# A change to a kernel

A Trainium2 kernel in raw Bass. Each change is traced through the code before it is run; then its result is given, and at the end why.

## The inputs

From the reference program:

~~~python
kernel_name = 'mk_seq_postln_d1_jaxref_r4_386a6e'
_drawn_inputs = setup_inputs
def setup_inputs(seed: int=0):
    np.random.seed(seed)
    _w = jnp.asarray
    def _L0_attn_setup():
        import jax, jax.numpy as jnp
        import numpy as np
        B, N, D = (2, 1024, 512)
        H, DH, W = (8, 128, 128)
        SCALE = 8.0
        def _l2norm(t):
            return t / jnp.maximum(jnp.linalg.norm(t, axis=-1, keepdims=True), 1e-12)
        key = jax.random.key(seed)
        ks = jax.random.split(key, 5)
        return {'x': jax.random.normal(ks[0], (B, N, D), jnp.float32), 'Wq': jax.random.normal(ks[1], (H * DH, D), jnp.float32) * 0.02, 'Wkv': jax.random.normal(ks[2], (2 * H * DH, D), jnp.float32) * 0.02, 'q_scale': jnp.ones((DH,), jnp.float32), 'k_scale': jnp.ones((DH,), jnp.float32), 'Wg': jax.random.normal(ks[3], (H, D), jnp.float32) * 0.02, 'bg': jnp.zeros((H,), jnp.float32), 'Wo': jax.random.normal(ks[4], (D, H * DH), jnp.float32) * 0.02}
    _L0_attn_in = _L0_attn_setup()
    def _L0_ffn_setup():
        import jax, jax.numpy as jnp
        import numpy as np
        B, S, DIM = (2, 512, 512)
        INTER = 256
        E = 8
        K = 2
        N_SHARED = 1
        ROUTE_SCALE = 1.0
        key = jax.random.key(seed)
        ks = jax.random.split(key, 8)
        s_in = 1.0 / np.sqrt(DIM)
        s_hid = 1.0 / np.sqrt(INTER)
        return {'x': jax.random.normal(ks[0], (B, S, DIM), dtype=jnp.float32), 'gate_w': jax.random.normal(ks[1], (E, DIM), dtype=jnp.float32) * s_in, 'w1': jax.random.normal(ks[2], (E, INTER, DIM), dtype=jnp.float32) * s_in, 'w2': jax.random.normal(ks[3], (E, DIM, INTER), dtype=jnp.float32) * s_hid, 'w3': jax.random.normal(ks[4], (E, INTER, DIM), dtype=jnp.float32) * s_in, 'ws1': jax.random.normal(ks[5], (N_SHARED * INTER, DIM), dtype=jnp.float32) * s_in, 'ws2': jax.random.normal(ks[6], (DIM, N_SHARED * INTER), dtype=jnp.float32) * s_hid, 'ws3': jax.random.normal(ks[7], (N_SHARED * INTER, DIM), dtype=jnp.float32) * s_in}
    _L0_ffn_in = _L0_ffn_setup()
    _d = {'L0_attn_x': _L0_attn_in['x'], 'L0_attn_Wq': _L0_attn_in['Wq'], 'L0_attn_Wkv': _L0_attn_in['Wkv'], 'L0_attn_q_scale': _L0_attn_in['q_scale'], 'L0_attn_k_scale': _L0_attn_in['k_scale'], 'L0_attn_Wg': _L0_attn_in['Wg'], 'L0_attn_bg': _L0_attn_in['bg'], 'L0_attn_Wo': _L0_attn_in['Wo'], 'L0_ffn_gate_w': _L0_ffn_in['gate_w'], 'L0_ffn_w1': _L0_ffn_in['w1'], 'L0_ffn_w2': _L0_ffn_in['w2'], 'L0_ffn_w3': _L0_ffn_in['w3'], 'L0_ffn_ws1': _L0_ffn_in['ws1'], 'L0_ffn_ws2': _L0_ffn_in['ws2'], 'L0_ffn_ws3': _L0_ffn_in['ws3']}
    _x0 = _d['L0_attn_x']
    _d['L0_attn_x'] = jax.random.normal(jax.random.fold_in(jax.random.key(seed), 1), (4, 1024, 512), dtype=_x0.dtype)
    del _x0
    return _d
def setup_inputs(seed=0):
    import zlib
    import numpy as np
    out = dict(_drawn_inputs(seed))
    spreads = {'L0_attn_q_scale': (1.0, 0.6), 'L0_attn_k_scale': (1.0, 0.6), 'L0_attn_bg': (0.0, 0.8)}
    factors = {'L0_attn_Wq': 2.705, 'L0_attn_Wg': 5.837}
    for name, (base, spread) in spreads.items():
        noise = np.random.default_rng([zlib.crc32(name.encode()), seed]).standard_normal(out[name].shape)
        drawn = base * np.exp(spread * noise) if base else spread * noise
        out[name] = jnp.asarray(drawn.astype(out[name].dtype))
    for name, factor in factors.items():
        out[name] = (out[name] * factor).astype(out[name].dtype)
    return out
~~~

## The kernel

This version passes the check below. Parts that the changes do not touch are left out, as marked.

~~~python
from contextlib import ExitStack
import concourse.bass as bass
from concourse import mybir
ALU = mybir.AluOpType
ACT = mybir.ActivationFunctionType
F32 = mybir.dt.float32
F32R = mybir.dt.float32r
U32 = mybir.dt.uint32
I32 = mybir.dt.int32
AX_X = mybir.AxisListType.X
P = 128
D = 512
DC = D // P
H = 8
T = 4096
NT = T // P
BLOCKS = 8
E = 8
I = 256
IC = I // P
EPS = 1e-5
BIG = 1e38
GRP = 512
HPG = GRP // P
NX = (2 * T + E * (P - 1)) // P
NX += NX % 2
S1 = 22
POOL_SPLITS = 2
NQ = NX + NT
NCOL = 3 * H * P + H
NSC = 2 * NT
def block_kernel(nc, x, xT, wqkvT, woT, wgT, bg, qs, ks, gateT, w13T, w2T, out):
    x2_d = nc.dram_tensor("x2_d", [T, D], F32, kind="Internal").ap()
    slot_d = nc.dram_tensor("slot_d", [NX * P, 2], F32, kind="Internal").ap()
    eo_d = nc.dram_tensor("eo_d", [2 * T + NX * P, D], F32, kind="Internal").ap()
    z_d = nc.dram_tensor("z_d", [T, D], F32, kind="Internal").ap()
    with ExitStack() as ctx:
        def sem(name):
            return ctx.enter_context(nc.semaphore(name))
        def sbuf(stack, name, shape, dt=F32):
            return stack.enter_context(nc.sbuf_tensor(name, shape, dt))
        bank = [ctx.enter_context(nc.psum_tensor(f"bank{i}", [P, GRP], F32)) for i in range(8)]
        psA, psS, psT, psO, psY = bank[0:2], bank[2:4], bank[4:6], bank[6], bank[7]
# ... lines 44 to 57 left out
        sa = ExitStack()
# ... lines 59 to 68 left out
        qks = sbuf(sa, "qks", [P, 1])
# ... lines 70 to 73 left out
        xt = sbuf(sa, "xt", [P, 2, DC, P])
        xh = sbuf(sa, "xh", [P, 2, DC, P], F32R)
        xl = sbuf(sa, "xl", [P, 2, DC, P], F32R)
        xr = sbuf(sa, "xr", [P, 2, D])
        sq = sbuf(sa, "sq", [P, GRP])
        ssum = sbuf(sa, "ssum", [P, HPG])
        ssmax = sbuf(sa, "ssmax", [P, HPG])
        rnorm = sbuf(sa, "rnorm", [P, HPG])
        qkn = sbuf(sa, "qkn", [P, 4, GRP])
        qT = sbuf(sa, "qT", [P, H, P])
        kT = sbuf(sa, "kT", [P, 2, H, P])
        vv = sbuf(sa, "vv", [P, 2, H, P])
        pp = sbuf(sa, "pp", [P, H, 2 * P])
        mx = sbuf(sa, "mx", [P, H])
        nmx = sbuf(sa, "nmx", [P, H])
        esum = sbuf(sa, "esum", [P, H])
        zb = sbuf(sa, "zb", [P, H])
        ez = sbuf(sa, "ez", [P, H])
        gden = sbuf(sa, "gden", [P, H])
        gs = sbuf(sa, "gs", [P, H])
        pT = sbuf(sa, "pT", [P, HPG, 2 * P])
        oh = sbuf(sa, "oh", [P, H, P], F32R)
        ol = sbuf(sa, "ol", [P, H, P], F32R)
        x2h = sbuf(sa, "x2h", [P, DC, P], F32R)
        x2l = sbuf(sa, "x2l", [P, DC, P], F32R)
        stage = [pp[:, :, :].rearrange("p h (a c) -> p (h a c)", c=GRP // 2).rearrange("p (c n) -> p c n", n=GRP),
                 kT[:, :, :, :].rearrange("p s h d -> p (s h d)").rearrange("p (c n) -> p c n", n=GRP)]
        stage += [passing[:, i, :, :] for i in range(4)]
        sa.close()
        sb = ExitStack()
        s3 = ExitStack()
        ga = sbuf(s3, "ga", [P, 2, 2, D])
        gb = sbuf(s3, "gb", [P, 2, 2, D])
        zl = sbuf(s3, "zl", [P, 2, 2, D])
        oo = sbuf(s3, "oo", [P, 2, D])
        ve2 = sbuf(s3, "ve2", [P, 2])
# ... lines 110 to 151 left out
        kv_clear = sem("kv_clear")
# ... lines 153 to 157 left out
        qks_s = sem("qks_s")
# ... lines 159 to 163 left out
        sq_s = sem("sq_s")
        ss_s = sem("ss_s")
        ssmax_s = sem("ssmax_s")
        rn_s = sem("rn_s")
        scaled = sem("scaled")
        z_read = sem("z_read")
        ez_s = sem("ez_s")
        v_s = sem("v_s")
        tr_s = sem("tr_s")
        trev = sem("trev")
        sim_s = sem("sim_s")
        mask_s = sem("mask_s")
        masked = sem("masked")
        nmx_s = sem("nmx_s")
        exp_s = sem("exp_s")
        gden_s = sem("gden_s")
        gs_s = sem("gs_s")
        pn_s = sem("pn_s")
        pt_s = sem("pt_s")
# ... lines 183 to 187 left out
        res_s = sem("res_s")
# ... lines 189 to 247 left out
        PROJ = ["q0", "k0", "q1", "k1", "v0", "v1", "v2"]
        QKV_COLS = {"q0": 0, "k0": H * P, "q1": GRP, "k1": H * P + GRP, "v0": 2 * H * P, "v1": 2 * H * P + GRP,
                    "v2": 2 * H * P + GRP + GRP // 2}
        QKV_WIDTH = {"v1": GRP // 2, "v2": GRP // 2 + H}
        PROJ_QK = ["q0", "k0", "q1", "k1"]
        W_LOADS = ["q0", "k0", "q1", "k1", "v0", "v1"]
        def projected(s, name):
            return 7 * s + PROJ.index(name) + 1
        NW = 8
        def in_steps(eng, step):
            for s in range(4):
                step(s, s % 2)
            with eng.Fori(2, NT // 2) as i:
                step(2 * i, 0, middle=True)
                step(2 * i + 1, 1, middle=True)
            step(NT, 0)
            step(NT + 1, 1)
            step(NT + 2, 0)
        def settled(eng):
            eng.sem_inc(turns[eng.engine], 1)
        def stages(s, middle):
            return (middle or s < NT), (middle or 1 <= s <= NT), (middle or 2 <= s <= NT + 1), (middle or s >= 3)
        def kind(q):
            return None if q < 0 or q >= NQ else "ex" if S1 <= q < S1 + NX else "sh"
        def row(q, q0):
            return q - S1 if kind(q0) == "ex" else q if q0 < S1 else q - NX
        def shape_of(q):
            return ([kind(q + k) for k in range(-4, 4)], min(q, 8), q < 2 * E, q < 2 * E - 2,
                    max(-12, q - S1) if q < S1 else 0, max(0, min(q - S1 - NX, 5)))
        def taken(q, q0):
            return (res_s2 if kind(q0) == "sh" else wres_s), row(q, q0) + 1
        def stored(q, q0):
            return (eo_out if kind(q0) == "sh" else exo_out)[q0 % 2], 8 * (row(q, q0) - q0 % 2) + 16
# ... lines 281 to 295 left out
        PAIRS = NT // 2
        FIRST = S1 + NX
        LATER = range(NQ - FIRST - 1, PAIRS + 2)
        SLOT_BANK = 4 + (S1 - 3) % 2
        M_STEP = 19
        ZS_PARTS = ((0, 4), (4, NT - S1))
        def z_of(c, c0):
            return zl[:, c0 % 2, :, :] if c0 < S1 // 2 else zs[:, 2 * c0 - S1:2 * c0 - S1 + 2, :]
        def combining(q0):
            return FIRST + 1 <= q0 < NQ
        def phase_a_over(eng):
            eng.wait_ge(lg_read, NT)
            for q in x2_out:
                eng.wait_ge(q, 16 * NT // 2)
# ... lines 310 to 321 left out
            def weights(e, n, part):
                if part == 0 and not (isinstance(n, int) and n == 0):
                    sp.wait_ge(f_lo, n)
                    settled(sp)
                c = slice(part * DC // 2, (part + 1) * DC // 2)
                src = w13T[bass.ds(e, 1), :, :].rearrange("a (c p) n -> p (a c) n", p=P)
                sp.dma_start(fs[:, c, :], src[:, c, :]).then_inc(fs_in, 16)
            def load(q, q0):
                sp.dma_start(bx[:, q0 % 2, :], x2_d[bass.ds(row(q, q0) * P, P), :]).then_inc(bx_in[q0 % 2], 16)
            def load_residual(q, q0):
                if q0 >= 2:
                    sp.wait_ge(*stored(q - 2, q0 - 2))
                    settled(sp)
                sp.dma_start(eo[:, q0 % 2, :], x2_d[bass.ds(row(q, q0) * P, P), :]).then_inc(res_in[q0 % 2], 16)
# ... lines 336 to 438 left out
        def _(pool):
            def split_x(s, par, first=False):
                pool.wait_ge(xt_in[par], 8 * (s - par) + 16)
                if not first:
                    pool.wait_ge(proj, 7 * (s - 1))
                settled(pool)
                pool.tensor_copy(xh[:, par, :, :], xt[:, par, :, :]).then_inc(x_hi, 1)
                pool.wait_ge(x_hi, s + 1)
                pool.tensor_tensor(xl[:, par, :, :], xt[:, par, :, :], xh[:, par, :, :].bitcast(F32), ALU.subtract)\
                    .then_inc(x_lo, 1)
# ... lines 449 to 474 left out
            def routing_constants():
# ... lines 476 to 479 left out
                pool.iota(rev[:, :, :], pattern=[[0, NT], [-1, E]], base=E, channel_multiplier=0,
                          allow_small_or_imprecise_dtypes=True).then_inc(b_const, 1)
                pool.iota(jx[:, :, :], pattern=[[1, NX], [0, E]], base=0, channel_multiplier=0,
                          allow_small_or_imprecise_dtypes=True).then_inc(b_const, 1)
                pool.wait_ge(b_const, 5)
                pool.affine_select(out=tri[:, :], in_=tri[:, :], compare_op=ALU.is_ge, fill=0.0, base=-1,
                                   pattern=[[1, P]], channel_multiplier=-1).then_inc(b_const, 1)
                pool.memset(carry[:, :, 0:1], 0.0).then_inc(b_const, 1)
            def power(n, first=False):
                pool.wait_ge(ssmax_s, n + 1)
                if not first:
                    pool.wait_ge(scaled, n)
                pool.tensor_tensor(rnorm[:, :], ssmax[:, :], nhalf[:, :], ALU.pow).then_inc(rn_s, 1)
            def normalise(u, g):
                pool.wait_ge(gs_s, 2 * u + g + 1)
                pool.wait_ge(exp_s, 2 * u + g + 1)
                pool.tensor_tensor(pp[:, g * HPG:(g + 1) * HPG, :], pp[:, g * HPG:(g + 1) * HPG, :],
                                   gs[:, g * HPG:(g + 1) * HPG].unsqueeze(2).to_broadcast([P, HPG, 2 * P]),
                                   ALU.mult).then_inc(pn_s, 1)
            def step(s, par, middle=False):
                proj_on, attn_on, out_on, route_on = stages(s, middle)
                if proj_on:
                    power(4 * s, first=(not middle and s == 0))
                if attn_on:
                    normalise(s - 1, 0)
                if out_on:
                    pool.wait_ge(ve_s, s - 1)
                    pool.tensor_tensor(rstd[:, :], vareps[:, :], nhalf[:, 0:1], ALU.pow).then_inc(rstd_s, 1)
                if proj_on:
                    power(4 * s + 1)
                    power(4 * s + 2)
                if attn_on:
                    normalise(s - 1, 1)
                if proj_on:
                    power(4 * s + 3)
                if middle or s + 1 < NT:
                    split_x(s + 1, 1 - par, first=(not middle and s == 0))
                if not middle and s == NT:
                    routing_constants()
            in_steps(pool, step)
            phase_a_over(pool)
            def scatter_records():
                pool.wait_ge(tok_zero, 16)
                pool.wait_ge(slots_s, 1)
                for i in range(NT):
                    for k in range(2):
                        pool.indirect_dma_start(out=slot_d,
                                                out_offset=bass.IndirectOffsetOnAxis(slot_u[:, k, i:i + 1], 0),
                                                in_=rec[:, i, k, :], in_offset=None).then_inc(scat, 16)
            def gather(q, q0):
                par = q0 % 2
                pool.wait_ge(tx_s, q - 1)
                settled(pool)
                pool.tensor_copy(idxc[:, par, :], idx_u[:, bass.ds(row(q, q0), 1)]).then_inc(idxc_s, 1)
                pool.wait_ge(idxc_s, row(q, q0) + 1)
                settled(pool)
                pool.indirect_dma_start(out=bx[:, par, :], out_offset=None, in_=x2_d,
                                        in_offset=bass.IndirectOffsetOnAxis(idxc[:, par, :], 0)).then_inc(bxg_in[par], 16)
            def scatter_results(q, q0):
                par = q0 % 2
                if q0 >= S1 + 2:
                    pool.wait_ge(*stored(q - 2, q0 - 2))
                    settled(pool)
                pool.tensor_copy(dstc[:, par, :], dst_u[:, bass.ds(row(q, q0), 1)]).then_inc(dstc_s, 1)
                pool.wait_ge(*taken(q, q0))
                settled(pool)
                pool.wait_ge(dstc_s, row(q, q0) + 1)
                settled(pool)
                pool.indirect_dma_start(out=eo_d, out_offset=bass.IndirectOffsetOnAxis(dstc[:, par, :], 0),
                                        in_=eo[:, par, :], in_offset=None).then_inc(exo_out[par], 16)
            def combine(c, c0):
                if 1 <= c0 <= PAIRS:
                    if c0 >= 3:
                        pool.wait_ge(o_s, 2 * c - 4)
                        settled(pool)
                    pool.wait_ge(fve, c)
                    pool.tensor_tensor(rs2[:, 1 - c0 % 2, :], ve2[:, :], nhalf[:, 0:2], ALU.pow).then_inc(frs, 1)
# ... lines 557 to 578 left out
        def _(act):
            act.dma_start(wgs[:, 0, :, :], wgT.rearrange("(c p) n -> p c n", p=P)).then_inc(wg_in, 16)
            act.dma_start(wgs[:, 1, :, :], gateT.rearrange("(c p) n -> p c n", p=P)).then_inc(wg_in, 16)
            act.dma_start(bgb[:, :], bg.partition_broadcast(P)).then_inc(small_in, 16)
            act.dma_start(qks[:, :], qs.rearrange("(p a) -> p a", a=1)).then_inc(small_in, 16)
            act.dma_start(ksc[:, :], ks.rearrange("(p a) -> p a", a=1)).then_inc(small_in, 16)
            def weight_high(n):
                act.wait_ge(w_in[n % 6], 16 * (n // 6 + 1))
                if n < 6:
                    c0 = QKV_COLS[W_LOADS[n]]
                    dst = wh[:, :, c0:c0 + GRP]
                else:
                    act.wait_ge(w_lo, 6)
                    dst = woh[:, (n - 6) * HPG:(n - 5) * HPG, :]
                act.activation(dst, stage[n % 6], ACT.Copy).then_inc(w_hi, 1)
            weight_high(0)
            act.wait_ge(wg_in, 32)
            act.activation(wh[:, :, 3 * H * P:NCOL], wgs[:, 0, :, :], ACT.Copy)
            act.activation(wgp[:, :, 0, :], wgs[:, 1, :, :], ACT.Copy).then_inc(wg_split, 1)
            weight_high(1)
            def split_w(dst, n):
                act.wait_ge(fs_in, 32 * n + 32)
                act.activation(dst, fs[:, :, :], ACT.Copy).then_inc(f_hi, 1)
            def split_b(q, q0):
                par = q0 % 2
                act.wait_ge(tx_s, q + 1)
                if q0 >= 2:
                    act.wait_ge(h_s, q - 1)
                act.activation(bh[:, par, :, :], bank[par][:, :], ACT.Copy).then_inc(bx_hi, 1)
            def squares(s, j, n, first=False):
                act.wait_ge(proj, projected(s, PROJ_QK[j]))
                if not first:
                    act.wait_ge(ss_s, n)
                act.activation(sq[:, :], psA[j % 2][:, :], ACT.Square).then_inc(sq_s, 1)
            def heads_T(u, g, par, middle):
                act.wait_ge(tr_s, 4 * u + 2 * g + 1)
                if middle or u >= 1:
                    act.wait_ge(sim_s, 4 * (u - 1) + 2 * g + 2)
                act.activation(qT[:, g * HPG:(g + 1) * HPG, :], psT[0][:, :], ACT.Copy, scale=qks[:, 0:1])\
                   .then_inc(trev, 1)
                act.wait_ge(tr_s, 4 * u + 2 * g + 2)
                if not middle and u == 0 and g == 0:
                    act.wait_ge(w_lo, NW)
                act.activation(kT[:, par, g * HPG:(g + 1) * HPG, :], psT[1][:, :], ACT.Copy).then_inc(trev, 1)
            def exps(u, g):
                act.wait_ge(nmx_s, 2 * u + g + 1)
                for h in range(g * HPG, (g + 1) * HPG):
                    ins = act.activation(pp[:, h, :], pp[:, h, :], ACT.Exp, bias=nmx[:, h:h + 1],
                                         accum_out=esum[:, h:h + 1])
                ins.then_inc(exp_s, 1)
            def p_T(u, g, first):
                for b in range(2):
                    act.wait_ge(pt_s, 4 * u + 2 * g + b + 1)
                    if b == 0 and not first:
                        act.wait_ge(pv_s, 2 * u + g)
                    act.activation(pT[:, 2 * b:2 * b + 2, :], psT[b][:, :], ACT.Copy).then_inc(ptev, 1)
            def o_high(u, g, first):
                act.wait_ge(pv_s, 2 * u + g + 1)
                if not first:
                    act.wait_ge(wo_s, u)
                act.activation(oh[:, g * HPG:(g + 1) * HPG, :], psO[:, :], ACT.Copy).then_inc(o_hi, 1)
            def v_copy(s, g, par, wait):
                act.wait_ge(proj, projected(s, f"v{g}"))
                if wait:
                    act.wait_ge(pv_s, 2 * (s - 1) + g + 1)
                if g == 0:
                    act.activation(vv[:, par, 0:HPG, :], psA[0][:, :], ACT.Copy).then_inc(v_s, 1)
                    return
                act.activation(vv[:, par, HPG:HPG + 2, :], psA[1][:, 0:GRP // 2], ACT.Copy)
                act.wait_ge(proj, projected(s, "v2"))
                act.activation(vv[:, par, HPG + 2:H, :], psY[:, 0:GRP // 2], ACT.Copy).then_inc(v_s, 1)
            def step(s, par, middle=False):
                proj_on, attn_on, out_on, route_on = stages(s, middle)
# ... lines 652 to 661 left out
                        weight_high(n)
                    v_copy(0, 0, 0, False)
                if attn_on:
                    heads_T(u, 0, 1 - par, middle)
                if attn_on:
                    act.wait_ge(z_read, u + 1)
                    if not u_first:
                        act.wait_ge(gden_s, 2 * u)
                    act.activation(ez[:, :], zb[:, :], ACT.Exp, scale=-1.0).then_inc(ez_s, 1)
                    exps(u, 0)
                    heads_T(u, 1, 1 - par, middle)
                if proj_on and not first:
                    squares(s, 1, 4 * s + 1)
                    squares(s, 2, 4 * s + 2)
                if attn_on:
                    exps(u, 1)
                if proj_on and not first:
                    squares(s, 3, 4 * s + 3)
                if attn_on:
                    p_T(u, 0, u_first)
# ... lines 682 to 690 left out
                if out_on:
                    act.wait_ge(x2t_s, w + 1)
                    if middle or w >= 1:
                        act.wait_ge(lg_s, w)
                    act.activation(x2h[:, :, :], psT[0][:, :], ACT.Copy).then_inc(x2_hi, 1)
                if proj_on:
                    v_copy(s, 1, par, attn_on)
# ... lines 698 to 701 left out
            def combine(c, c0):
                if 2 <= c0 <= PAIRS + 1:
                    b = c0 % 2
                    act.wait_ge(fnm, c - 1)
                    for k in range(2):
                        if c0 >= 3:
                            act.wait_ge(o_out[k], 16 * (c - 2))
                        act.activation(oo[:, k, :], z_of(c - 2, c0 - 2)[:, k, :], ACT.Identity, bias=nm2[:, b, k:k + 1],
                                       scale=rs2[:, b, k:k + 1]).then_inc(o_s, 1)
# ... lines 711 to 737 left out
        def _(pe):
            def turn_tokens(q, q0):
                par = q0 % 2
                landed = bxg_in if kind(q0) == "ex" else bx_in
                pe.wait_ge(landed[par], 8 * (row(q, q0) - par) + 16)
                if q0 >= 2:
                    pe.wait_ge(bx_lo, q - 1)
                for c in range(DC):
                    mm = pe.transpose(bank[par][:, c * P:(c + 1) * P], bx[:, par, c * P:(c + 1) * P], ident[:, :])
                mm.then_inc(tx_s, 1)
            def expert_at(j):
                settled(pe)
                return nc.values_load(expert_of[0:1, bass.ds(j, 1)], engines=[mybir.EngineType.PE], min_val=0,
                                      max_val=E - 1, skip_runtime_bounds_check_because="it is a count cut off at E - 1")
            def hidden(q, q0):
                par = q0 % 2
                pe.wait_ge(bx_lo, q + 1)
                if q0 >= 2:
                    pe.wait_ge(g_s, q - 1)
                if q0 == 0:
                    pe.wait_ge(f_lo, 1)
                if q0 == S1:
                    pe.wait_ge(f_lo, E + 1)
                if kind(q0) == "ex":
                    e = expert_at(row(q, q0))
                    hi, lo = (w[:, bass.ds(e, 1), :, :].rearrange("p a c n -> p (a c) n") for w in (w13h, w13l))
                else:
                    hi, lo = sh13h[:, :, :], sh13l[:, :, :]
                for c in range(DC):
                    for k, (a, b) in enumerate(((bh, hi), (bh, lo), (bl, hi))):
                        mm = pe.matmul(bank[2 + par][:, :], a[:, par, c, :], b[:, c, :], start=(c == 0 and k == 0),
                                       stop=(c == DC - 1 and k == 2))
                mm.then_inc(h_s, 1)
            def turn_g(q, q0):
                par = q0 % 2
                pe.wait_ge(g_s, q + 1)
                if q0 >= 2:
                    pe.wait_ge(gt_s, q - 1)
                for m in range(IC):
                    mm = pe.transpose(bank[4 + par][:, m * P:(m + 1) * P], gg[:, par, m * P:(m + 1) * P], ident[:, :])
                mm.then_inc(tg_s, 1)
# ... lines 779 to 796 left out
            def count_choices():
                pe.wait_ge(b_const, 7)
                pe.wait_ge(rt, M_STEP)
                for n, sums in enumerate((tri, ones)):
                    pe.matmul(bank[7][:, n * NT * E:(n + 1) * NT * E], sums[:, :],
                              wide_t[5][:, :, :].rearrange("p t e -> p (t e)"), start=True, stop=True)\
                      .then_inc(counts, 1)
            def project(s, name, par, first, route_on=False, s_out=False):
# ... lines 805 to 827 left out
                for c in range(DC):
                    for k, (a, wt) in enumerate(((xh, wh), (xh, wl), (xl, wh))):
                        mm = pe.matmul(b[:, 0:n], a[:, par, c, :], wt[:, c, cols], start=(c == 0 and k == 0),
                                       stop=(c == DC - 1 and k == 2))
                mm.then_inc(proj, 1)
            def router(v, wait_read):
                pe.wait_ge(x2_lo, v + 1)
                if wait_read:
                    pe.wait_ge(v_s, 2 * NT)
                    pe.wait_ge(lg_read, v)
                for c in range(DC):
                    for k, a in enumerate((x2h, x2l)):
                        mm = pe.matmul(psA[1][:, 2 * E:4 * E], a[:, c, :],
                                       wgp[:, c, :, :].rearrange("p a e -> p (a e)"),
                                       start=(c == 0 and k == 0), stop=(c == DC - 1 and k == 1))
                mm.then_inc(lg_s, 1)
            def turn_qk(u, g, first):
                for b in range(2):
                    pe.wait_ge(scaled, 4 * u + 2 * g + b + 1)
                    if g == 1:
                        pe.wait_ge(trev, 4 * u + b + 1)
                    elif b == 0 and first is None:
                        pe.wait_ge(x2_lo, u - 1)
# ... lines 851 to 853 left out
                    for h in range(HPG):
                        mm = pe.transpose(psT[b][:, h * P:(h + 1) * P], qkn[:, 2 * g + b, h * P:(h + 1) * P],
                                          ident[:, :])
                    mm.then_inc(tr_s, 1)
            def scores(u, g, first):
                pe.wait_ge(trev, 4 * u + 2 * g + 2)
                if first and g == 0:
                    pe.wait_ge(kv_clear, 2)
                for b in range(2):
                    if not (first and g == 0):
                        pe.wait_ge(masked, 8 * u + 4 * (g - 1) + 2 * b + 2)
                    for hh in range(2):
                        h = g * HPG + 2 * b + hh
                        mm = pe.matmul(psS[b][:, hh * 2 * P:(hh + 1) * 2 * P], qT[:, h, :], kT[:, :, h, :],
                                       start=True, stop=True)
                    mm.then_inc(sim_s, 1)
            def turn_p(u, g):
                pe.wait_ge(pn_s, 2 * u + g + 1)
                for b in range(2):
                    if g == 0:
                        pe.wait_ge(trev, 4 * u + 3 + b)
                    else:
                        pe.wait_ge(ptev, 4 * u + 1 + b)
                    for hh in range(2):
                        for k in range(2):
                            mm = pe.transpose(psT[b][:, (2 * hh + k) * P:(2 * hh + k + 1) * P],
                                              pp[:, g * HPG + 2 * b + hh, k * P:(k + 1) * P], ident[:, :])
                    mm.then_inc(pt_s, 1)
            def values(u, g, first):
                pe.wait_ge(ptev, 4 * u + 2 * g + 2)
                pe.wait_ge(v_s, 2 * u + g + 1)
                if not (first and g == 0):
                    pe.wait_ge(o_lo, 2 * u + g)
                for hh in range(HPG):
                    for k in range(2):
                        mm = pe.matmul(psO[:, hh * P:(hh + 1) * P], vv[:, k, g * HPG + hh, :],
                                       pT[:, hh, k * P:(k + 1) * P], start=(k == 0), stop=(k == 1))
                mm.then_inc(pv_s, 1)
            def project_out(w, first, gated):
                pe.wait_ge(o_lo, 2 * w + 2)
                if not first:
                    pe.wait_ge(res_s, w)
                else:
                    pe.wait_ge(w_lo, NW)
                if gated:
                    pe.wait_ge(z_read, w + 2)
                    pe.wait_ge(v_s, 2 * w + 4)
                for h in range(H):
                    for k, (a, b) in enumerate(((oh, woh), (oh, wol), (ol, woh))):
                        mm = pe.matmul(psY[:, :], a[:, h, :], b[:, h, :], start=(h == 0 and k == 0),
                                       stop=(h == H - 1 and k == 2))
                mm.then_inc(wo_s, 1)
            def turn_x2(w, par):
                pe.wait_ge(x2_s, w + 1)
                for c in range(DC):
                    mm = pe.transpose(psT[0][:, c * P:(c + 1) * P], xr[:, par, c * P:(c + 1) * P], ident[:, :])
                mm.then_inc(x2t_s, 1)
            def step(s, par, middle=False):
                proj_on, attn_on, out_on, route_on = stages(s, middle)
# ... lines 913 to 920 left out
                    pe.wait_ge(consts, 11)
                if proj_on:
                    project(s, "q0", par, first)
                if attn_on:
                    turn_qk(u, 0, None if (middle or s >= 3) else u_first)
                if route_on:
                    if proj_on:
                        pe.wait_ge(v_s, 2 * s)
                    router(s - 3, not proj_on)
                if attn_on:
                    scores(u, 0, u_first)
                if out_on:
                    project_out(w, w_first, gated=(middle or w + 1 < NT))
                if not middle and s == NT + 1:
                    pe.wait_ge(masked, 8 * NT)
                    hidden(0, 0)
                if attn_on:
                    turn_qk(u, 1, u_first)
                if proj_on:
                    project(s, "k0", par, first, route_on)
                if attn_on:
                    scores(u, 1, u_first)
# ... lines 943 to 982 left out
        def _(dve):
            dve.memset(vv[:, 1, :, :], 0.0).then_inc(kv_clear, 1)
            def weight_low(n):
                dve.wait_ge(w_hi, n + 1)
                if n < 6:
                    c0 = QKV_COLS[W_LOADS[n]]
                    hi, lo = wh[:, :, c0:c0 + GRP], wl[:, :, c0:c0 + GRP]
                else:
                    hi, lo = (q[:, (n - 6) * HPG:(n - 5) * HPG, :] for q in (woh, wol))
                dve.tensor_tensor(lo, stage[n % 6], hi.bitcast(F32), ALU.subtract).then_inc(w_lo, 1)
# ... lines 993 to 1000 left out
            dve.scalar_tensor_tensor(out=qks[:, :], in0=qks[:, :], scalar=8.0, in1=ksc[:, :],
                                     op0=ALU.mult, op1=ALU.mult).then_inc(qks_s, 1)
            def split_w(dst, hi, n):
                dve.wait_ge(f_hi, n + 1)
                dve.tensor_tensor(dst, fs[:, :, :], hi.bitcast(F32), ALU.subtract).then_inc(f_lo, 1)
            def split_b(q, q0):
                par = q0 % 2
                dve.wait_ge(bx_hi, q + 1)
                dve.tensor_tensor(bl[:, par, :, :].rearrange("p c n -> p (c n)"), bank[par][:, :],
                                  bh[:, par, :, :].rearrange("p c n -> p (c n)").bitcast(F32), ALU.subtract)\
                   .then_inc(bx_lo, 1)
            def sums(s, j, first=False):
                n = 4 * s + j
                dve.wait_ge(sq_s, n + 1)
                if not first:
                    dve.wait_ge(ssmax_s, n)
                dve.tensor_reduce(ssum[:, :], sq[:, :].rearrange("p (h d) -> p h d", d=P), AX_X, ALU.add)\
                   .then_inc(ss_s, 1)
                dve.wait_ge(ss_s, n + 1)
                if not first:
                    dve.wait_ge(rn_s, n)
                dve.tensor_scalar(ssmax[:, :], ssum[:, :], 1e-24, None, ALU.max).then_inc(ssmax_s, 1)
            def scale(s, j, attn_on):
                n = 4 * s + j
                dve.wait_ge(rn_s, n + 1)
                if attn_on:
                    dve.wait_ge(tr_s, 4 * (s - 1) + j + 1)
                dve.tensor_tensor(qkn[:, j, :].rearrange("p (h d) -> p h d", d=P),
                                  psA[j % 2][:, :].rearrange("p (h d) -> p h d", d=P),
                                  rnorm[:, :].unsqueeze(2).to_broadcast([P, HPG, P]), ALU.mult).then_inc(scaled, 1)
            def mask_max(u, g, upar, first):
                for b in range(2):
                    dve.wait_ge(sim_s, 4 * u + 2 * g + b + 1)
                    if b == 0 and not first:
                        dve.wait_ge(pt_s, 4 * (u - 1) + 2 * g + 2)
                        dve.wait_ge(exp_s, 2 * (u - 1) + g + 1)
                    settled(dve)
                    for hh in range(2):
                        h = g * HPG + 2 * b + hh
                        dve.tensor_tensor_reduce(
                            pp[:, h, :], psS[b][:, hh * 2 * P:(hh + 1) * 2 * P],
                            mask[:, upar, :, :].rearrange("p k j -> p (k j)"), 1.0, -3e38, ALU.add, ALU.max,
                            mx[:, h:h + 1]).then_inc(masked, 1)
                dve.wait_ge(masked, 8 * u + 4 * g + 4)
                dve.tensor_scalar(nmx[:, g * HPG:(g + 1) * HPG], mx[:, g * HPG:(g + 1) * HPG], -1.0, None, ALU.mult)\
                   .then_inc(nmx_s, 1)
            def gate_scale(u, g, first):
                c = slice(g * HPG, (g + 1) * HPG)
                dve.wait_ge(exp_s, 2 * u + g + 1)
                if g == 0:
                    dve.wait_ge(ez_s, u + 1)
                dve.scalar_tensor_tensor(out=gden[:, c], in0=ez[:, c], scalar=1.0, in1=esum[:, c],
                                         op0=ALU.add, op1=ALU.mult).then_inc(gden_s, 1)
                dve.wait_ge(gden_s, 2 * u + g + 1)
                if not first:
                    dve.wait_ge(pn_s, 2 * (u - 1) + g + 1)
                dve.reciprocal(gs[:, c], gden[:, c]).then_inc(gs_s, 1)
            def o_low(u, g):
                dve.wait_ge(o_hi, 2 * u + g + 1)
                dve.tensor_tensor(ol[:, g * HPG:(g + 1) * HPG, :].rearrange("p h d -> p (h d)"), psO[:, :],
                                  oh[:, g * HPG:(g + 1) * HPG, :].rearrange("p h d -> p (h d)").bitcast(F32),
                                  ALU.subtract).then_inc(o_lo, 1)
            def add_gate(s, first=False):
                dve.wait_ge(v_s, 2 * s + 2)
                if not first:
                    dve.wait_ge(ez_s, s)
                dve.tensor_tensor(zb[:, :], psY[:, GRP // 2:GRP // 2 + H], bgb[:, :], ALU.add).then_inc(z_read, 1)
            def first_tile():
                sums(0, 0, True)
                for j in range(4):
                    if j > 0:
                        sums(0, j)
                    weight_low(j + 2)
                    scale(0, j, False)
                weight_low(6)
                weight_low(7)
                add_gate(0, True)
                dve.wait_ge(w_lo, NW)
                dve.memset(kT[:, 1, :, :], 0.0).then_inc(kv_clear, 1)
                dve.wait_ge(consts, 11)
            def layernorm_stats(src, n, bn, m, v, prev):
                dve.bn_stats(bn6[:, :], src).then_inc(bn, 1)
                dve.wait_ge(bn, n + 1)
                settled(dve)
                dve.bn_aggr(mv[:, :], bn6[:, :]).then_inc(m, 1)
                dve.wait_ge(m, n + 1)
                if prev:
                    dve.wait_ge(prev, n)
                dve.tensor_scalar(vareps[:, :], mv[:, 1:2], EPS, None, ALU.add).then_inc(v, 1)
            def step(s, par, middle=False):
# ... lines 1091 to 1097 left out
                    return
                if proj_on:
                    sums(s, 0)
                    scale(s, 0, attn_on)
                if route_on:
                    dve.wait_ge(lg_s, s - 2)
                    dve.tensor_copy(logits[:, bass.ds(s - 3, 1), :], psA[1][:, 2 * E:4 * E].unsqueeze(1))\
                       .then_inc(lg_read, 1)
                if attn_on:
                    mask_max(u, 0, 1 - par, u_first)
                    gate_scale(u, 0, u_first)
                if out_on:
                    dve.wait_ge(wo_s, w + 1)
                    dve.wait_ge(xr_in[par], 8 * (w - par) + 16)
                    dve.tensor_tensor(xr[:, par, :], psY[:, :], xr[:, par, :], ALU.add).then_inc(res_s, 1)
                    dve.wait_ge(res_s, w + 1)
                    layernorm_stats(xr[:, par, :], w, bn_s, mv_s, ve_s, None if w_first else rstd_s)
                    dve.wait_ge(rstd_s, w + 1)
                    dve.tensor_scalar(xr[:, par, :], xr[:, par, :], mv[:, 0:1], rstd[:, 0:1], ALU.subtract, ALU.mult)\
                       .then_inc(x2_s, 1)
                if proj_on:
                    sums(s, 1)
                if attn_on:
                    mask_max(u, 1, 1 - par, u_first)
                if proj_on:
                    scale(s, 1, attn_on)
                    sums(s, 2)
                    scale(s, 2, attn_on)
                if attn_on:
                    gate_scale(u, 1, u_first)
                if proj_on:
                    sums(s, 3)
                    scale(s, 3, attn_on)
                if attn_on:
                    o_low(u, 0)
# ... lines 1133 to 1151 left out
            def chained(ins):
                route_step[0] += 1
                ins.then_inc(rt, 1)
                dve.wait_ge(rt, route_step[0])
            def per_tile(ap):
                return ap.unsqueeze(2).to_broadcast(wide)
# ... lines 1158 to 1180 left out
            def flat(t):
                return t[:, :, :].rearrange("p e t -> p (e t)")
            def count_runs():
                dve.wait_ge(counts, 2)
                chained(dve.tensor_copy(before, bank[7][:, 0:NT * E].rearrange("p (t e) -> p t e", e=E)))
                chained(dve.tensor_copy(tot[:, :, :], bank[7][:, NT * E:2 * NT * E].rearrange("p (t e) -> p e t", e=E)))
                dve.sem_inc(cnt_read, 1)
                chained(dve.tensor_tensor_scan(flat(inc), flat(carry), flat(tot), 0.0, ALU.mult, ALU.add))
                chained(dve.tensor_tensor(tot[:, :, :], inc[:, :, :], tot[:, :, :], ALU.subtract))
            def place_runs():
                chained(dve.tensor_scalar(small_i[:, 0, :], inc[:, :, NT - 1], float(P - 1), None, ALU.add))
                chained(dve.tensor_scalar(small_i[:, 1, :], small_i[:, 0, :], 7, None, ALU.arith_shift_right))
                chained(dve.tensor_copy(small[:, 0, :], small_i[:, 1, :]))
                chained(dve.tensor_tensor_scan(small[:, 1, :], ones[:, 0:E], small[:, 0, :], 0.0, ALU.mult, ALU.add))
                chained(dve.tensor_tensor(small[:, 2, :], small[:, 1, :], small[:, 0, :], ALU.subtract))
                chained(dve.tensor_scalar(small[:, 3, :], small[:, 2, :], float(P), None, ALU.mult))
            def place_tokens():
                chained(dve.tensor_tensor(work, before, tot[:, :, :].rearrange("p e t -> p t e"), ALU.add))
                chained(dve.tensor_tensor(work, work, small[:, 3, :].unsqueeze(1).to_broadcast(wide), ALU.add))
                for k, chosen in enumerate((first_e, second_e)):
                    chained(dve.tensor_tensor(left, work, chosen, ALU.mult))
                    chained(dve.tensor_reduce(r_m[:, :], left, AX_X, ALU.add))
                    chained(dve.tensor_copy(slot_u[:, k, :], r_m[:, :]))
            def place_experts():
                chained(dve.tensor_tensor(jx[:, :, :], jx[:, :, :], small[:, 1, :].unsqueeze(1).to_broadcast([P, NX, E]),
                                          ALU.is_ge))
                dve.wait_ge(tok_zero, 16)
                chained(dve.tensor_reduce(slot_f[:, 0, :], jx[:, :, :], AX_X, ALU.add))
                chained(dve.tensor_scalar(expert_of[:, :], slot_f[:, 0, :], float(E - 1), None, ALU.min))
                dve.sem_inc(slots_s, 1)
            def slot_contents():
                dve.wait_ge(tok_turned, 2)
                chained(dve.tensor_copy(slot_f[:, 0, :], bank[SLOT_BANK][:, I:I + NX]))
                chained(dve.tensor_copy(slot_w[:, :], bank[SLOT_BANK][:, I + NX:I + 2 * NX]))
                chained(dve.tensor_copy(dst_u[:, :], slot_f[:, 0, :]))
                chained(dve.tensor_scalar(slot_f[:, 1, :], slot_f[:, 0, :], float(T), float(T), ALU.is_ge, ALU.mult))
                chained(dve.tensor_tensor(slot_f[:, 0, :], slot_f[:, 0, :], slot_f[:, 1, :], ALU.subtract))
                chained(dve.tensor_scalar(idx_u[:, :], slot_f[:, 0, :], float(T - 1), None, ALU.min))
                dve.sem_inc(idx_s, 1)
# ... lines 1220 to 1243 left out
            def mean_share(c, c0):
                b = c0 % 2
                dve.wait_ge(frs, c + 1)
                if c0 >= 2:
                    dve.wait_ge(o_s, 2 * c - 2)
                dve.scalar_tensor_tensor(out=nm2[:, b, :], in0=mv2[:, b, :, 0], scalar=-1.0, in1=rs2[:, b, :],
                                         op0=ALU.mult, op1=ALU.mult).then_inc(fnm, 1)
            def combine(c, c0):
                if 2 <= c0 <= PAIRS + 1:
                    mean_share(c - 2, c0 - 2)
                if 1 <= c0 <= PAIRS:
                    total(c - 1, c0 - 1)
# ... lines 1256 to 1295 left out
    def set_mask(s, i, first=False):
        if not first:
            dve.wait_ge(masked, 8 * (s - 1))
        dve.tensor_scalar(mask[:, 0, 1, :], prevm[:, :], flag[:, bass.ds(i, 1)], None, ALU.add).then_inc(mask_s, 1)
        dve.wait_ge(mask_s, i + 1)
# ... lines 1301 to 1311 left out
_INS = ["x", "xT", "wqkvT", "woT", "wgT", "bg", "qs", "ks", "gateT", "w13T", "w2T"]
def kernel(**inputs):
# ... lines 1314 to 1326 left out
        "woT": a["L0_attn_Wo"].T,
        "wgT": a["L0_attn_Wg"].T,
        "bg": a["L0_attn_bg"],
        "qs": a["L0_attn_q_scale"],
        "ks": a["L0_attn_k_scale"],
        "gateT": a["L0_ffn_gate_w"].T,
        "w13T": w13.transpose(0, 2, 1),
        "w2T": w2.transpose(0, 2, 1),
    }
    nc = _bacc.Bacc("TRN2", target_bir_lowering=False, num_devices=1)
    arrays, args = {}, []
    for name in _INS:
        arr = _np.ascontiguousarray(laid[name])
        arrays[f"in_{name}"] = arr
        args.append(nc.dram_tensor(f"in_{name}", arr.shape, _mybir.dt.from_np(arr.dtype), kind="ExternalInput").ap())
    out = nc.dram_tensor("out_0", (T, D), F32, kind="ExternalOutput").ap()
    block_kernel(nc, *args, out)
    r = _run(nc, [arrays], core_ids=[0])
    return r.results[0]["out_0"].reshape(a["L0_attn_x"].shape)
~~~

## The check

Each version is built for the chip and then run in the instruction-level simulator with its race detector on. The run must end, and the outputs must be finite and agree with the reference within bounds. A version can fail by a data race, a semaphore race, a deadlock, NaN or inf, wrong values, a read of memory that it has not written, or a refusal by the build. The simulator fills memory that was never written with NaN and refuses most reads of bytes that still belong to an earlier tile.

## Change 1, to the kernel above

~~~diff
--- before.py
+++ after.py
@@ -80,8 +80,13 @@
         ssmax = sbuf(sa, "ssmax", [P, HPG])
         rnorm = sbuf(sa, "rnorm", [P, HPG])
         qkn = sbuf(sa, "qkn", [P, 4, GRP])
-        qT = sbuf(sa, "qT", [P, H, P])
-        kT = sbuf(sa, "kT", [P, 2, H, P])
+        qTh = sbuf(sa, "qTh", [P, H, P], F32R)
+        qTl = sbuf(sa, "qTl", [P, H, P], F32R)
+        sk = ExitStack()
+        passing_k = sbuf(sk, "passing_k", [P, DC, GRP])
+        sk.close()
+        kTh = sbuf(sa, "kTh", [P, 2, H, P], F32R)
+        kTl = sbuf(sa, "kTl", [P, 2, H, P], F32R)
         vv = sbuf(sa, "vv", [P, 2, H, P])
         pp = sbuf(sa, "pp", [P, H, 2 * P])
         mx = sbuf(sa, "mx", [P, H])
@@ -97,7 +102,7 @@
         x2h = sbuf(sa, "x2h", [P, DC, P], F32R)
         x2l = sbuf(sa, "x2l", [P, DC, P], F32R)
         stage = [pp[:, :, :].rearrange("p h (a c) -> p (h a c)", c=GRP // 2).rearrange("p (c n) -> p c n", n=GRP),
-                 kT[:, :, :, :].rearrange("p s h d -> p (s h d)").rearrange("p (c n) -> p c n", n=GRP)]
+                 passing_k[:, :, :]]
         stage += [passing[:, i, :, :] for i in range(4)]
         sa.close()
         sb = ExitStack()
@@ -170,6 +175,7 @@
         ez_s = sem("ez_s")
         v_s = sem("v_s")
         tr_s = sem("tr_s")
+        qk_hi = sem("qk_hi")
         trev = sem("trev")
         sim_s = sem("sim_s")
         mask_s = sem("mask_s")
@@ -500,13 +506,14 @@
                 proj_on, attn_on, out_on, route_on = stages(s, middle)
                 if proj_on:
                     power(4 * s, first=(not middle and s == 0))
-                if attn_on:
-                    normalise(s - 1, 0)
                 if out_on:
                     pool.wait_ge(ve_s, s - 1)
                     pool.tensor_tensor(rstd[:, :], vareps[:, :], nhalf[:, 0:1], ALU.pow).then_inc(rstd_s, 1)
                 if proj_on:
                     power(4 * s + 1)
+                if attn_on:
+                    normalise(s - 1, 0)
+                if proj_on:
                     power(4 * s + 2)
                 if attn_on:
                     normalise(s - 1, 1)
@@ -614,12 +621,12 @@
                 act.wait_ge(tr_s, 4 * u + 2 * g + 1)
                 if middle or u >= 1:
                     act.wait_ge(sim_s, 4 * (u - 1) + 2 * g + 2)
-                act.activation(qT[:, g * HPG:(g + 1) * HPG, :], psT[0][:, :], ACT.Copy, scale=qks[:, 0:1])\
-                   .then_inc(trev, 1)
+                act.activation(qTh[:, g * HPG:(g + 1) * HPG, :], psT[0][:, :], ACT.Copy, scale=qks[:, 0:1])\
+                   .then_inc(qk_hi, 1)
                 act.wait_ge(tr_s, 4 * u + 2 * g + 2)
                 if not middle and u == 0 and g == 0:
                     act.wait_ge(w_lo, NW)
-                act.activation(kT[:, par, g * HPG:(g + 1) * HPG, :], psT[1][:, :], ACT.Copy).then_inc(trev, 1)
+                act.activation(kTh[:, par, g * HPG:(g + 1) * HPG, :], psT[1][:, :], ACT.Copy).then_inc(qk_hi, 1)
             def exps(u, g):
                 act.wait_ge(nmx_s, 2 * u + g + 1)
                 for h in range(g * HPG, (g + 1) * HPG):
@@ -668,8 +675,8 @@
                     if not u_first:
                         act.wait_ge(gden_s, 2 * u)
                     act.activation(ez[:, :], zb[:, :], ACT.Exp, scale=-1.0).then_inc(ez_s, 1)
+                    heads_T(u, 1, 1 - par, middle)
                     exps(u, 0)
-                    heads_T(u, 1, 1 - par, middle)
                 if proj_on and not first:
                     squares(s, 1, 4 * s + 1)
                     squares(s, 2, 4 * s + 2)
@@ -864,8 +871,9 @@
                         pe.wait_ge(masked, 8 * u + 4 * (g - 1) + 2 * b + 2)
                     for hh in range(2):
                         h = g * HPG + 2 * b + hh
-                        mm = pe.matmul(psS[b][:, hh * 2 * P:(hh + 1) * 2 * P], qT[:, h, :], kT[:, :, h, :],
-                                       start=True, stop=True)
+                        for k, (a, w) in enumerate(((qTh, kTh), (qTh, kTl), (qTl, kTh))):
+                            mm = pe.matmul(psS[b][:, hh * 2 * P:(hh + 1) * 2 * P], a[:, h, :], w[:, :, h, :],
+                                           start=(k == 0), stop=(k == 2))
                     mm.then_inc(sim_s, 1)
             def turn_p(u, g):
                 pe.wait_ge(pn_s, 2 * u + g + 1)
@@ -927,10 +935,10 @@
                     if proj_on:
                         pe.wait_ge(v_s, 2 * s)
                     router(s - 3, not proj_on)
+                if out_on:
+                    project_out(w, w_first, gated=(middle or w + 2 < NT))
                 if attn_on:
                     scores(u, 0, u_first)
-                if out_on:
-                    project_out(w, w_first, gated=(middle or w + 1 < NT))
                 if not middle and s == NT + 1:
                     pe.wait_ge(masked, 8 * NT)
                     hidden(0, 0)
@@ -1028,6 +1036,20 @@
                 dve.tensor_tensor(qkn[:, j, :].rearrange("p (h d) -> p h d", d=P),
                                   psA[j % 2][:, :].rearrange("p (h d) -> p h d", d=P),
                                   rnorm[:, :].unsqueeze(2).to_broadcast([P, HPG, P]), ALU.mult).then_inc(scaled, 1)
+            def heads_low(u, g, upar, first):
+                heads = slice(g * HPG, (g + 1) * HPG)
+                dve.wait_ge(qk_hi, 4 * u + 2 * g + 1)
+                if not first:
+                    dve.wait_ge(sim_s, 4 * (u - 1) + 2 * g + 2)
+                if first and g == 0:
+                    dve.wait_ge(qks_s, 1)
+                dve.scalar_tensor_tensor(out=qTl[:, heads, :].rearrange("p h d -> p (h d)"), in0=psT[0][:, :],
+                                         scalar=qks[:, 0:1], in1=qTh[:, heads, :].rearrange("p h d -> p (h d)").bitcast(F32),
+                                         op0=ALU.mult, op1=ALU.subtract).then_inc(trev, 1)
+                dve.wait_ge(qk_hi, 4 * u + 2 * g + 2)
+                dve.tensor_tensor(kTl[:, upar, heads, :].rearrange("p h d -> p (h d)"), psT[1][:, :],
+                                  kTh[:, upar, heads, :].rearrange("p h d -> p (h d)").bitcast(F32), ALU.subtract)\
+                   .then_inc(trev, 1)
             def mask_max(u, g, upar, first):
                 for b in range(2):
                     dve.wait_ge(sim_s, 4 * u + 2 * g + b + 1)
@@ -1076,7 +1098,8 @@
                 weight_low(7)
                 add_gate(0, True)
                 dve.wait_ge(w_lo, NW)
-                dve.memset(kT[:, 1, :, :], 0.0).then_inc(kv_clear, 1)
+                dve.memset(kTh[:, 1, :, :].bitcast(F32), 0.0)
+                dve.memset(kTl[:, 1, :, :].bitcast(F32), 0.0).then_inc(kv_clear, 1)
                 dve.wait_ge(consts, 11)
             def layernorm_stats(src, n, bn, m, v, prev):
                 dve.bn_stats(bn6[:, :], src).then_inc(bn, 1)
@@ -1104,23 +1127,29 @@
                     dve.tensor_copy(logits[:, bass.ds(s - 3, 1), :], psA[1][:, 2 * E:4 * E].unsqueeze(1))\
                        .then_inc(lg_read, 1)
                 if attn_on:
-                    mask_max(u, 0, 1 - par, u_first)
-                    gate_scale(u, 0, u_first)
+                    heads_low(u, 0, 1 - par, u_first)
                 if out_on:
                     dve.wait_ge(wo_s, w + 1)
                     dve.wait_ge(xr_in[par], 8 * (w - par) + 16)
                     dve.tensor_tensor(xr[:, par, :], psY[:, :], xr[:, par, :], ALU.add).then_inc(res_s, 1)
                     dve.wait_ge(res_s, w + 1)
                     layernorm_stats(xr[:, par, :], w, bn_s, mv_s, ve_s, None if w_first else rstd_s)
+                if attn_on:
+                    mask_max(u, 0, 1 - par, u_first)
+                    heads_low(u, 1, 1 - par, u_first)
+                if out_on:
                     dve.wait_ge(rstd_s, w + 1)
                     dve.tensor_scalar(xr[:, par, :], xr[:, par, :], mv[:, 0:1], rstd[:, 0:1], ALU.subtract, ALU.mult)\
                        .then_inc(x2_s, 1)
                 if proj_on:
                     sums(s, 1)
                 if attn_on:
+                    gate_scale(u, 0, u_first)
+                if proj_on:
+                    scale(s, 1, attn_on)
+                if attn_on:
                     mask_max(u, 1, 1 - par, u_first)
                 if proj_on:
-                    scale(s, 1, attn_on)
                     sums(s, 2)
                     scale(s, 2, attn_on)
                 if attn_on:
@@ -1333,7 +1362,7 @@
         "w13T": w13.transpose(0, 2, 1),
         "w2T": w2.transpose(0, 2, 1),
     }
-    nc = _bacc.Bacc("TRN2", target_bir_lowering=False, num_devices=1)
+    nc = _bacc.Bacc("TRN2", target_bir_lowering=False, num_devices=1, dynamic_dma_scratch_size=4096)
     arrays, args = {}, []
     for name in _INS:
         arr = _np.ascontiguousarray(laid[name])
~~~

### Trace

1. The diff, hunk by hunk.
 - `qT`, `kT` become F32R pairs `qTh/qTl`, `kTh/kTl`; `passing_k` is opened and closed in its own stack; `stage[1]` becomes `passing_k`.
 - New semaphore `qk_hi`.
 - Pool `step`: `normalise(s-1, 0)` moves after `power(4*s+1)`.
 - ACT `heads_T` writes `qTh/kTh` and increments `qk_hi`; `heads_T(u,1)` moves before `exps(u,0)`.
 - PE `scores` issues three matmuls per head into `psS`.
 - PE `project_out` moves before `scores(u,0)`; its flag goes from `w + 1 < NT` to `w + 2 < NT`.
 - DVE gains `heads_low` (reads `psT`, writes `qTl/kTl`, increments `trev`), two memsets, and a new order in `step`.
 - `dynamic_dma_scratch_size=4096`.

2. Space and aliasing. `qTl` adds 4096 bytes per partition and `kTl` adds 2·8·128·4 = 8192, so 12288 in all. The scratch goes from the 16 KiB the Trainium skill gives for SBUF to 4096, which returns 12288. The net is zero if the setting is per partition; how the builder counts it is not printed. `passing_k` is 4·512·4 = 8192 bytes and `kTh` opens at the same place with 8192, so stage 1 overlays exactly `kTh`. Is a staged weight overwritten early? ACT's first `kTh` write has `act.wait_ge(w_lo, NW)`, and the DVE memset follows `dve.wait_ge(w_lo, NW)`. `kTl` lies past it and holds no staged weight. Closed.

3. `psT` handover for u=0, g=0. PE raises `tr_s` to 1 and 2. ACT writes `qTh` (`qk_hi`=1), then `kTh` (2). DVE waits `qk_hi` ≥ 1, reads `psT[0]`, `trev`=1; waits ≥ 2, reads `psT[1]`, `trev`=2. ACT and DVE therefore never read one bank together: DVE starts on a bank after ACT's increment for it. PE `turn_qk(0,1)` waits `trev` ≥ 1 and ≥ 2 before rewriting banks 0 and 1; `turn_p(0,0)` waits 3 and 4. For u=10, g=1 the waits are 43 and 44, produced by the same two DVE lines. Closed.

4. Reuse of the operands. Does `heads_T(u,g)` overwrite `qTh` while DVE still subtracts from it? It waits `sim_s` ≥ 4(u−1)+2g+2, and those scores waited `trev` for `heads_low(u−1,g)`. DVE's own writes to `qTl/kTl` wait on that same `sim_s`. At u=5, g=0 both wait 18. The slot of `kTh` written at u was last used by `scores(u−1,g)`, covered by that count. At u=0, the other slot is zeroed: two memsets, the increment on the second; the VectorE queue is strict FIFO by the Trainium skill's PSUM page, and `scores` waits `kv_clear` ≥ 2. The later slot-1 writes come after those scores.

5. Operands. `heads_low` takes one PSUM tensor and one SBUF tensor, with a [P,1] pointer scalar, within the Trainium skill's one-PSUM-input rule. The first use waits `qks_s` ≥ 1. The value is `psT*qks - qTh`, which is the remainder of what ACT rounded. In `scores`, each head half has its own start/stop group of three; the second half's start clears bits only after the first half's group is finished. No error of value appears.

6. Could the new order lock up? Take a middle step. DVE `heads_low(u,0)` needs `heads_T(u,0)`, which needs `turn_qk(u,0)`. DVE then needs `wo_s` ≥ w+1: `project_out` now precedes `scores`, and needs `o_lo` 2w+2 and `z_read` w+2 = s, both from step s−1. `mask_max(u,0)` needs `scores(u,0)`, which has `trev` 4u+2. `heads_low(u,1)` needs ACT's `heads_T(u,1)`, now ahead of `exps(u,0)`, and PE's `turn_qk(u,1)`; neither waits on later DVE work. `sums(s,1)` needs `squares(s,1)`, after `exps(u,0)`, whose `nmx_s` is already raised. Pool runs `power(4s)`, the `rstd` power, `power(4s+1)`, then `normalise(u,0)`, whose `gs_s` comes from `gate_scale` right after `sums(s,1)`. `scale(s,1)` follows with `rn_s` available. No cycle in the printed lines.

7. The flag. With `gated`, PE runs `pe.wait_ge(z_read, w + 2)` and `pe.wait_ge(v_s, 2 * w + 4)` before writing `psY`. Why they exist: in step s−1 = w+1, `v2` and the gate logits lie in `psY`; ACT's `v_copy` reads `psY[:, 0:GRP // 2]` and DVE's `add_gate` reads `psY[:, GRP // 2:GRP // 2 + H]`, raising `z_read` to s. Runs by hand, NT=32: s=2, w=0, gated; middle steps pass True; s=32, w=30: before, 31 < 32 held and the waits were 32 and 64; after, 32 < 32 is false, so both waits go. At s=33, w=31, there is no projection in step 32, so none is needed. Exactly one trip loses its guard, the one following the last projected tile 31.

8. Does another PE wait stand in at s=32? `proj_on` is false, so `router(29, True)` runs first and waits `v_s` ≥ 64. That closes ACT's read of `psY`. It does not close DVE's: `add_gate(31)` itself starts only after `dve.wait_ge(v_s, 64)`, so both PE and DVE are released by the same increment. Other printed PE waits before the write: `scaled` 125 and 126, `x2_lo` 30, `lg_read` 29, `o_lo` 62, `res_s` 30. All are DVE events of step 31 or earlier. `scaled` 126 comes before DVE's last part of step 31, so it gives nothing.

9. Only `o_lo` 62 and `x2_lo` 30 could imply `add_gate(31)`, if DVE issued it ahead of `o_low(30,1)` or the x2 split. Those lines of DVE `step` are left out, so that order cannot be shown. ACT's `z_read` ≥ 32 wait for `ez` comes after its `heads_T(31,0)`; before the change `scores(31,0)` preceded the write, but even that needed only `heads_T`, so it gave no cover either. After the change PE reaches `project_out(30)` sooner still.

10. Consequence if uncovered: a TensorE write of `psY[:, :]` (all 512 columns) against a VectorE read of columns 256 to 263 in the same bank and all quadrants. The Trainium skill says such a pair is a bank collision that hardware does not arbitrate, and PE and DVE are ordered by semaphores only. The read would also take output-projection numbers for the gate of tile 31.

11. Weighing. The operand split, `psT` handover, aliasing and order of queues close on printed lines. The one printed guard removed is `z_read` for w=30, and no printed line replaces it; a left-out order on DVE might. Forecast: a data race on `psY` between `add_gate(31)` and `project_out(30)`, with wrong gate values only as its later effect.

Verdict before the run: it fails with a data race (chance of passing: 29 in 100).

### Result

The version failed with a data race.

~~~text
PsumBankConflict: PSUM bank conflict (core 0): PE WRITE(bank7) and the earlier DVE READ(bank7) both use PSUM bank 7, partitions 0-31, and nothing orders them: the earlier instruction is DVE instruction #1523 and engine PE is only synchronized with DVE instructions through #1522.
Prior Instruction I-6335 : DVE TensorTensor wait:S[ez_s]>=R[DVE_tmp_6202] out=[dt.float32@zb_set:[[8, 128], [1, 8]]] in=[dt.float32@bank7_set+256:[[512, 128], [1, 8]], dt.float32@bgb_set:[[8, 128], [1, 8]]] op=AluOpType.add  update:S[z_read]++1
Current Instruction I-3740 :  PE Matmult wait:S[res_s]>=30 out=[dt.float32@bank7_set:[[512, 128], [1, 512]]] in=[dt.float32r@woh_set:[[4096, 128], [1, 512]], dt.float32r@oh_set:[[1024, 128], [1, 128]]] start_tensor_calc=True stop_tensor_calc=False tile_size=(128, 128) tile_position=(0, 0) 
~~~

## Trying a fix

Steps 7 to 10 found this: bank7 is `psY`, the DVE read of columns 256 to 263 is `add_gate(31)`, and PE's write, waiting `res_s` >= 30, is `project_out(30)`. With `w + 2 < NT` its `z_read` >= 32 wait is gone. The bound `w + 1 < NT` restores it.

~~~diff
--- before.py
+++ after.py
@@ -937,5 +937,5 @@
                     router(s - 3, not proj_on)
                 if out_on:
-                    project_out(w, w_first, gated=(middle or w + 2 < NT))
+                    project_out(w, w_first, gated=(middle or w + 1 < NT))
                 if attn_on:
                     scores(u, 0, u_first)
~~~

At w=30 PE again waits `z_read` >= 32 and `v_s` >= 64, so the read of `psY` is over before the write. Both counts come from step 31 work, and w=31 stays ungated, so no count is out of reach. `project_out` keeps its new place. The risk left is a second fault hidden behind the first, in the `psT` handover, in left-out lines or in the SBUF total. Chance of passing: 88 in 100.

The patched version passed the check.

The run confirms that restoring the bound cures the conflict on `psY`, and the fault the forecast feared behind the first did not show; the patched version was not run on a chip. The `z_read` wait is the ordering the program needs; the `v_s` wait that returns with it repeats at w = 30 the count that `router(29, True)` has already waited for. It gives up only the loosened guard at w = 30: the operand split and the moved `project_out` stay. No other printed place has the same slip.

## Why change 1 failed

The rule that decides the case is that two engines on one PSUM bank and quadrant need an order, and a count that releases both of them gives none. The first half comes from the message and the PSUM page of the Trainium skill, which says that such a collision raises an error and mostly corrupts the read, so a chip would be exposed to harm. Before the change, `w + 1 < NT` protected these lines.

The trace in hindsight. Steps 7 and 8 decided it and hold.

Step 9 is false where it says of the old `scores(31,0)` that "even that needed only `heads_T`". It also waited `masked`, by `8 * u + 4 * (g - 1) + 2 * b + 2`, for 246 and 248.

Step 9 left open, on unprinted DVE lines, whether `o_lo` 62 or `x2_lo` 30 implies `add_gate(31)`. The message settles that neither does. Step 6 also rested on partly left-out `step` lines; the patched version passed in that order, so no deadlock was hidden there.

To carry over. When a boundary condition on a wait is shifted, evaluate it at the last trips before and after, then ask whether each remaining wait follows the reader's completion or only the event that releases that reader.
